# A change to a kernel

A Trainium2 kernel in raw Bass. Each change is traced through the code before it is run; then its result is given, and at the end why.

## The inputs

From the reference program:

~~~python
kernel_name = 'mk_vit_tower_postln_d2_tok_img768_r4_0d3096'
~~~

The reference program's inputs, by name, type and shape:

~~~text
x: float32 [64, 96, 96, 3]
L0_tok_W_proj: float32 [768, 192]
L0_tok_b_proj: float32 [192]
L0_tok_pos_table: float32 [36, 192]
L0_attn_W_Q: float32 [12, 192, 64]
L0_attn_b_Q: float32 [12, 64]
L0_attn_W_K: float32 [12, 192, 64]
L0_attn_b_K: float32 [12, 64]
L0_attn_W_V: float32 [12, 192, 64]
L0_attn_b_V: float32 [12, 64]
L0_attn_W_O: float32 [12, 64, 192]
L0_attn_b_O: float32 [192]
L0_ffn_gumbel_weights: float32 [3]
L0_ffn_n1l_g: float32 [192]
L0_ffn_n1l_b: float32 [192]
L0_ffn_n1s_g: float32 [192]
L0_ffn_n1s_b: float32 [192]
L0_ffn_w_qkv: float32 [192, 576]
L0_ffn_w_proj: float32 [192, 192]
L0_ffn_b_proj: float32 [192]
L0_ffn_n2l_g: float32 [192]
L0_ffn_n2l_b: float32 [192]
L0_ffn_n2s_g: float32 [192]
L0_ffn_n2s_b: float32 [192]
L0_ffn_w_fc1: float32 [192, 768]
L0_ffn_b_fc1: float32 [768]
L0_ffn_w_fc2: float32 [768, 192]
L0_ffn_b_fc2: float32 [192]
L1_attn_w_qkv: float32 [576, 192]
L1_attn_b_qkv: float32 [576]
L1_attn_w_proj: float32 [192, 192]
L1_attn_b_proj: float32 [192]
L1_ffn_router_w: float32 [192, 8]
L1_ffn_w_gate: float32 [8, 192, 192]
L1_ffn_w_up: float32 [8, 192, 192]
L1_ffn_w_down: float32 [8, 192, 192]
L1_ffn_ws_gate: float32 [192, 768]
L1_ffn_ws_up: float32 [192, 768]
L1_ffn_ws_down: float32 [768, 192]
L1_ffn_sg_w: float32 [192, 1]
L1_ffn_sg_b: float32 [1]
~~~

## The kernel

This version passes the check below. Parts that the changes do not touch are left out, as marked.

~~~python
from contextlib import ExitStack
import numpy as np
import concourse.bass as bass
import concourse.mybir as mybir
F32 = mybir.dt.float32
F32R = mybir.dt.float32r
U32 = mybir.dt.uint32
ALU = mybir.AluOpType
ACT = mybir.ActivationFunctionType
AX = mybir.AxisListType
P = 128
IMAGES, SIDE, PATCH = 64, 96, 16
SEQ = (SIDE // PATCH) ** 2
TOK = IMAGES * SEQ
D = 192
DB = D - P
PATCH_K = PATCH * PATCH * 3
HEADS = 12
HID = 768
EXPERTS = 8
# ... lines 21 to 23 left out
UNIT = 2 * SEQ
UNITS = 4
TILE = 96
TILES = 3
WIDE = UNITS * UNIT
HB = HEADS // 2
MT = 128
MW = 3 * MT
BANK = 512
STAGED = 3
POS_TILES = 9
NT = TOK // P
RING = 9
# ... lines 37 to 39 left out
class Split:
    def __init__(self, sb, name, n):
        self.n = n
        self.a_hi = sb(name + "_a_hi", [P, n], F32R)
        self.a_lo = sb(name + "_a_lo", [P, n], F32R)
        self.b_hi = sb(name + "_b_hi", [P, n], F32R)
        self.b_lo = sb(name + "_b_lo", [P, n], F32R)
class SplitX:
    def __init__(self, sb, name, n):
# ... lines 49 to 64 stand in the diff
    nc.tensor.matmul(out, x.a_hi[:, toks], w.a_lo[:, cols], start=False, stop=False)
    nc.tensor.matmul(out, x.b[:, toks], w.b_hi[:, cols], start=False, stop=False)
# ... lines 67 to 69 left out
def rows(v, p):
# ... lines 71 to 74 left out
class Sems:
    def __init__(self, nc, prefix, kept):
        self._nc, self._prefix, self._made, self._kept = nc, prefix, {}, kept
# ... lines 78 to 85 left out
def run_stages(nc, ctx, stages):
    block = ctx.enter_context(nc.Block())
    def emit(eng, programs):
        parts = [program(eng) for program in programs]
        for n, part in enumerate(parts):
            following = parts[n + 1] if n + 1 < len(parts) else None
# ... lines 92 to 95 left out
    def _(sp):
        emit(sp, [stage[0] for stage in stages])
    @block.gpsimd
    def _(pool):
# ... lines 100 to 112 left out
class FirstTokens:
    def __init__(self, nc, psum, ident, neg_half, rows_, x, banks, ready, norm=None, room=None):
        self.nc, self.ident, self.neg_half, self.rows, self.ready, self.norm = nc, ident, neg_half, rows_, ready, norm
        self.a_hi, self.a_lo, self.b = (t[:, 0:MW] for t in (x.a_hi, x.a_lo, x.b))
        self.turned_a, self.turned_b = (psum[0:p, b * BANK:b * BANK + MW] for p, b in zip((P, DB), banks))
# ... lines 118 to 122 left out
        self.x_hat = part(0, 3 * D).rearrange("p (t n) -> p t n", t=3)
        self.x_a, self.x_b = part(3 * D, MW), part(3 * D + MW, MW)[0:DB]
        at = 3 * D + 2 * MW
        self.stats = part(at, 18).rearrange("p (t n) -> p t n", t=3)
        self.mean_var = part(at + 18, 6).rearrange("p (t n) -> p t n", t=3)
        self.var, self.rstd = part(at + 24, 3), part(at + 27, 3)
    ROOM = 3 * D + 2 * MW + 30
# ... lines 130 to 155 left out
    def turn(self, pe, S):
        if self.norm is None:
            pe.wait_ge(S[self.ready[0]], self.ready[1])
            of = self.rows
        else:
            pe.wait_ge(S["next_x_hat_ready"], 1)
            of = self.x_hat
        for t in range(3):
            self.nc.tensor.transpose(self.turned_a[:, t * P:(t + 1) * P], of[:, t, 0:P], self.ident[:, :])
            last = self.nc.tensor.transpose(self.turned_b[:, t * P:(t + 1) * P], of[:, t, P:D], self.ident[:, :])
        last.then_inc(S["next_turned"], 1)
    def round(self, act, S):
        nc = self.nc
        act.wait_ge(S["next_turned"], 1)
        if self.norm is not None:
            ga, gb, ba, bb = self.norm
            nc.scalar.activation(self.x_a, self.turned_a, ACT.Identity, bias=ba, scale=ga
                                 ).then_inc(S["next_affine"], 1)
            nc.scalar.activation(self.x_b, self.turned_b, ACT.Identity, bias=bb, scale=gb
                                 ).then_inc(S["next_affine"], 1)
            act.wait_ge(S["next_affine"], 2)
        nc.scalar.activation(self.a_hi, self.x_a, ACT.Copy).then_inc(S["next_rounded"], 1)
        nc.scalar.activation(self.b[0:DB, :], self.x_b, ACT.Copy).then_inc(S["next_rounded"], 1)
    def split(self, dve, S):
# ... lines 180 to 185 stand in the diff
        nc.tensor.matmul(out[:, 0:2 * D], ident[:, :], constants, start=True, stop=True)
def wide_stage(nc, kept, small, psum, ident, neg_half, name, rings, make_following, h_tok, w_q, w_k, w_v, w_o, bias, q_bias, k_bias, out_bias):
    groups, units = TOK // WIDE, TOK // UNIT
    per_group, chunks = units // groups, 6
    steps = units + 3
# ... lines 191 to 207 left out
    with Sems(nc, name, kept) as S, ExitStack() as ctx:
        def sb(nm, shape, dt=F32):
            return ctx.enter_context(nc.sbuf_tensor(f"{name}_{nm}", shape, dt))
        a_hi, a_lo, b_x = rings.a_hi, rings.a_lo, rings.b
# ... lines 212 to 222 left out
        stats, mean_var = sb("stats", [P, NT, 6]), sb("mean_var", [P, NT, 2])
        var_eps, rstd = sb("var_eps", [P, NT]), sb("rstd", [P, NT])
        def bank(b):
            return psum[:, b * BANK:(b + 1) * BANK]
# ... lines 227 to 242 left out
        following = make_following(q[0][:, :, :].rearrange("p c n -> p (c n)"))
        last = per_group * (groups - 1)
# ... lines 245 to 304 left out
            def transpose_x(g):
                if g > 0:
                    pe.wait_ge(S["v_copied"], 2 * tiles_upto(g - 1))
                for n, t in enumerate(new_tiles(g)):
                    nc.tensor.transpose(bank(0)[:, n * P:(n + 1) * P], h_tok[:, t, 0:P], ident[:, :])
                    last = nc.tensor.transpose(bank(1)[0:DB, n * P:(n + 1) * P], h_tok[:, t, P:D], ident[:, :])
                last.then_inc(S["x_transposed"], 1)
# ... lines 312 to 361 left out
            def turn(k):
                pe.wait_ge(S["normalised"], k + 1)
                for p in range(3):
                    if k >= 1:
                        pe.wait_ge(S["turned_copied"], 3 * (k - 1) + p + 1)
                    for n in range(4):
                        last = nc.tensor.transpose(
                            bank(3 + p)[0:UNIT, n * P:n * P + QP],
                            prob_x[k % 2][:, 4 * p + n, :, :].rearrange("p a n -> p (a n)"), ident[0:QP, 0:QP])
                    last.then_inc(S["turned"], 1)
# ... lines 372 to 545 left out
            def sum_up(k):
                dve.wait_ge(S["exp_done"], k + 1)
                dve.wait_ge(S["recip_ready"], k)
                nc.vector.tensor_reduce(row_sum[:, :], prob[k % 3][:, :, :], axis=AX.X, op=ALU.add
                                        ).then_inc(S["sum_ready"], 1)
                dve.wait_ge(S["sum_ready"], k + 1)
                if k < 2:
                    dve.wait_ge(S["recip_cleared"], k + 1)
                else:
                    dve.wait_ge(S["normalised"], k - 1)
                nc.vector.reciprocal(recip[k % 2][0:64, :, 0], row_sum[0:64, :])
                nc.vector.reciprocal(recip[k % 2][64:QP, :, 1], row_sum[64:QP, :]).then_inc(S["recip_ready"], 1)
# ... lines 558 to 600 left out
def narrow_stage(nc, S, ctx, psum, ident, neg_half, name, rings, following, h_tok, y_tok, w, out_ws, head_mask, qk_bias, k_bias_by_head,
                 bias_hk, norms, postnorm, side=None):
    groups, units = TOK // WIDE, TOK // UNIT
# ... lines 604 to 614 left out
    last, first_tiles = per_group * (groups - 1), tiles_upto(0)
    def sb(nm, shape, dt=F32):
        return ctx.enter_context(nc.sbuf_tensor(f"{name}_{nm}", shape, dt))
    a_hi, a_lo, b_x = rings.a_hi, rings.a_lo, rings.b
# ... lines 619 to 630 left out
    stats, mean_var = sb("stats", [P, NT, 6]), sb("mean_var", [P, NT, 2])
    var_eps, rstd = sb("var_eps", [P, NT]), sb("rstd", [P, NT])
    if prenorm:
        x_hat = sb("x_hat", [P, RING, D])
# ... lines 635 to 637 left out
    def bank(b):
        return psum[:, b * BANK:(b + 1) * BANK]
# ... lines 640 to 648 left out
        at = (ts[0] % RING) * P
        return slice(at, at + len(ts) * P)
    def group_cols(g):
        at = (g * WIDE) % (RING * P)
# ... lines 653 to 739 left out
        def transpose_x(g):
            pe.wait_ge(S["v_copied"], 3 * g)
            ts = new_tiles(g)
            if prenorm:
                pe.wait_ge(S["x_hat_ready"], g)
            for n, t in enumerate(ts):
                tok = x_hat[:, t % RING, :] if prenorm else h_tok[:, t, :]
                nc.tensor.transpose(bank(0)[:, n * P:(n + 1) * P], tok[:, 0:P], ident[:, :])
                last = nc.tensor.transpose(bank(1)[0:DB, n * P:(n + 1) * P], tok[:, P:D], ident[:, :])
            last.then_inc(S["x_transposed"], 1)
# ... lines 750 to 796 left out
        def turn(k):
            pe.wait_ge(S["normalised"], k + 1)
            if k >= 2:
                pe.wait_ge(S["turned_copied"], k - 1)
            flat = prob[k % 3][:, :, :].rearrange("p h n -> p (h n)")
            for n in range(4):
                last = nc.tensor.transpose(bank(4 + k % 2)[0:3 * SEQ, n * P:n * P + QP],
                                           flat[:, n * 3 * SEQ:(n + 1) * 3 * SEQ], ident[0:QP, 0:QP])
            last.then_inc(S["turned"], 1)
# ... lines 806 to 974 left out
    def vector(dve):
# ... lines 976 to 1023 left out
        def take_scores(k):
# ... lines 1025 to 1034 left out
            else:
                nc.vector.tensor_reduce(mx, ps, axis=AX.X, op=ALU.max).then_inc(S["max_done"], 1)
                dve.wait_ge(S["max_done"], k + 1)
                ins = nc.vector.tensor_tensor(pr, ps, mx.rearrange("p (h a) -> p h a", a=1)
                                              .to_broadcast([QP, HEADS, SEQ]), ALU.subtract)
                ins.then_inc(S["shifted"], 1)
        def sum_up(k):
            dve.wait_ge(S["exp_done"], k + 1)
            dve.wait_ge(S["recip_ready"], k)
            nc.vector.tensor_reduce(row_sum[:, :], prob[k % 3][:, :, :], axis=AX.X, op=ALU.add
                                    ).then_inc(S["sum_ready"], 1)
            dve.wait_ge(S["sum_ready"], k + 1)
            if k >= 2:
                dve.wait_ge(S["normalised"], k - 1)
            nc.vector.reciprocal(recip[k % 2][:, :], row_sum[:, :]).then_inc(S["recip_ready"], 1)
        def add_residual(t):
            dve.wait_ge(S["out_done"], t + 1)
            ins = nc.vector.tensor_tensor(y_tok[:, t, :], out_ps, h_tok[:, t, :], ALU.add)
# ... lines 1053 to 1055 left out
            dve.wait_ge(S["attn_added"], t + 1)
            nc.vector.bn_stats(stats[:, t, :], y_tok[:, t, :]).then_inc(S["stats_ready"], 1)
            wait_apart(dve, S["stats_ready"], t + 1)
            nc.vector.bn_aggr(mean_var[:, t, :], stats[:, t, :]).then_inc(S["mean_ready"], 1)
# ... lines 1060 to 1062 left out
        def post_norm(t):
            if postnorm:
                dve.wait_ge(S["rstd_ready"], t + 1)
                nc.vector.tensor_scalar(y_tok[:, t, :], y_tok[:, t, :], mean_var[:, t, 0:1], rstd[:, t:t + 1],
                                        ALU.subtract, ALU.mult).then_inc(S["y_ready"], 1)
# ... lines 1068 to 1070 left out
            pre_stat(1)
            pre_norm(1)
        for k in range(steps):
# ... lines 1074 to 1084 stand in the diff
            if j == 2 and g + 1 < groups:
                mask_keys_b(g + 1)
# ... lines 1087 to 1104 left out
def mlp_stage(nc, S, ctx, front, side, psum, ident, neg_half, name, xs, after, h_tok, x_tok, n_iter, w_up, b_up, w_dn, g, b_dn, b_dn_s,
              norm_large, norm_small, sorted_rows, pads_written):
    def sb(nm, shape, dt=F32):
        return ctx.enter_context(nc.sbuf_tensor(f"{name}_{nm}", shape, dt))
    w_dn_s = [sb(f"w_dn_s{n}", [P, HID // P, D // (n + 1)]) for n in range(3)]
    parts = [([(D, w_dn)], b_dn, norm_large),
             ([(D // (n + 1), w_dn_s[n]) for n in range(3)], b_dn_s, norm_small)]
    chunks = HID // P
    share = n_iter // len(parts)
# ... lines 1114 to 1119 stand in the diff
                body(part, j, (part, j + 1))
# ... lines 1121 to 1128 stand in the diff
    var_eps, rstd = sb("var_eps", [MT, 3]), sb("rstd", [MT, 3])
    def bank(b):
        return psum[:, b * BANK:(b + 1) * BANK]
# ... lines 1132 to 1138 stand in the diff
        sp.dma_start(pads[:, :, D:D + 2], pad_ids[:, :, :]).then_inc(pads_written, 16)
        sp.wait_ge(pads_written, 32)
    def gpsimd(pool):
# ... lines 1142 to 1145 left out
        def make_residual(i, part):
            out_bias = parts[part][1]
            pool.wait_ge(S["residual_ready"], i)
            pool.wait_ge(front["attn_added"], NT)
            now = slice(3 * i, 3 * i + 3)
            pool.wait_ge(S["mlp_added"], 3 * i)
# ... lines 1152 to 1162 left out
        def body(part, j, following):
# ... lines 1164 to 1166 left out
            if following:
                pool.wait_ge(S["x_hat_ready"], min(i + 2, n_iter - 1))
                make_residual(i + 1, following[0])
            if i + 3 < n_iter:
# ... lines 1171 to 1177 stand in the diff
        pre_pow(1)
        yield "head"
        pre_pow(2)
        make_residual(0, 0)
        over_iterations(pool, body)
    def tensor(pe):
# ... lines 1184 to 1271 stand in the diff
                gelu(part, j, range(per_iter[part]))
            if following:
                round_x(*following)
            else:
                after.round(act, S)
# ... lines 1277 to 1280 left out
    def vector(dve):
# ... lines 1282 to 1291 left out
        def pre_norm(i):
            p = i % 2
            dve.wait_ge(S["pre_rstd_ready"], i)
            if i >= 2:
                dve.wait_ge(S["x_transposed"], i - 1)
            for t in range(3):
                last = nc.vector.tensor_scalar(x_hat[:, t, :], x_tok[:, 3 * i + t, :], pre_mv[:, p, t, 0:1],
                                               pre_rstd[:, p, t:t + 1], ALU.subtract, ALU.mult)
            last.then_inc(S["x_hat_ready"], 1)
# ... lines 1301 to 1315 stand in the diff
            dve.wait_ge(S["down_done"], n)
            if t == 0:
                dve.wait_ge(S["residual_ready"], i + 1)
            nc.vector.tensor_tensor(h_tok[:, 3 * i + t, :], bank(3 + t)[:, 0:D], residual[:, t, :], ALU.add
                                    ).then_inc(S["mlp_added"], 1)
            dve.wait_ge(S["mlp_added"], n)
            nc.vector.bn_stats(stats[:, t, :], h_tok[:, 3 * i + t, :]).then_inc(S["stats_ready"], 1)
            wait_apart(dve, S["stats_ready"], n)
            nc.vector.bn_aggr(mean_var[:, t, :], stats[:, t, :]).then_inc(S["mean_ready"], 1)
# ... lines 1325 to 1327 left out
        def post_norm(i, t):
            dve.wait_ge(S["rstd_ready"], 3 * i + t + 1)
            nc.vector.tensor_scalar(h_tok[:, 3 * i + t, :], h_tok[:, 3 * i + t, :], mean_var[:, t, 0:1], rstd[:, t:t + 1],
                                    ALU.subtract, ALU.mult).then_inc(S["y_ready"], 1)
# ... lines 1332 to 1349 left out
        def scale_down():
            side.down_landed(dve)
# ... lines 1352 to 1357 stand in the diff
        pre_norm(1)
        dve.wait_ge(front["attn_added"], 9)
        pre_stat(2)
        yield "head"
        dve.wait_ge(front["attn_added"], NT)
        over_iterations(dve, body)
    return sync, gpsimd, tensor, scalar, vector
def moe_stage(nc, kept, psum, ident, neg_half, name, rings, h_rows, rows_2, dst, w_gu, w_router, sg_bias, w_dn_shared,
# ... lines 1366 to 1373 left out
    with Sems(nc, name, kept) as S, ExitStack() as ctx:
        def sb(nm, shape, dt=F32):
            return ctx.enter_context(nc.sbuf_tensor(f"{name}_{nm}", shape, dt))
# ... lines 1377 to 1388 left out
        both = sb("both", [P, NT + 1, EXPERTS])
# ... lines 1390 to 1397 left out
        at_f, at = sb("at_f", [1, SLOT_TILES]), sb("at", [1, SLOT_TILES], U32)
# ... lines 1399 to 1404 left out
        hid = [part(idle[1], (2 + n) * D, D) for n in range(2)]
# ... lines 1406 to 1408 left out
        stats, mean_var = picked[:, :, 0:6], picked[:, :, 6:8]
        var_eps, rstd = sb("var_eps", [P, NT]), sb("rstd", [P, NT])
        minus_mean, shift = slot_f[:, 0, :], slot_f[:, 1, :]
        def bank(b):
            return psum[:, b * BANK:(b + 1) * BANK]
# ... lines 1414 to 1517 left out
            def transpose_x(i):
                if i >= 2:
                    pe.wait_ge(S["x_split"], i - 1)
                for t in range(3):
                    nc.tensor.transpose(bank(6)[:, t * P:(t + 1) * P], h_rows[:, 3 * i + t, 0:P], ident[:, :])
                    last = nc.tensor.transpose(bank(7)[0:DB, t * P:(t + 1) * P], h_rows[:, 3 * i + t, P:D],
                                               ident[:, :])
                last.then_inc(S["x_transposed"], 1)
# ... lines 1526 to 1961 left out
def split_views(w, at, n, width=None, pad=None):
# ... lines 1963 to 1965 left out
    cols = src[:, first:first + n]
    return cols.rearrange("p (h e) -> p h e", e=width) if width else cols
def remainder_weight_jobs(nc, which, eng, S, stage_a, stage_b, jobs):
    for j, (_, n, parts) in enumerate(jobs):
# ... lines 1970 to 1977 left out
    dram, n, _ = jobs[j]
# ... lines 1979 to 1985 left out
    _, n, parts = jobs[j]
# ... lines 1987 to 1990 left out
        for first, count, views, width in parts:
# ... lines 1992 to 1994 left out
def embed_stage(nc, kept, following, psum, name, patches_t, tok_w, pos_rows, b_rows, h_tok, jobs, prepare):
    chunks, banks = PATCH_K // P, 6
    batches = [[0], [1]] + [[t, t + 1] for t in range(2, NT, 2)]
    with Sems(nc, name, kept) as S, ExitStack() as ctx:
        def sb(nm, shape, dt=F32):
            return ctx.enter_context(nc.sbuf_tensor(f"{name}_{nm}", shape, dt))
# ... lines 2001 to 2043 left out
        def _(dve):
# ... lines 2045 to 2060 left out
        def _(act):
# ... lines 2062 to 2071 left out
        def _(pool):
            prep["gpsimd"](pool)
            remainder_weight_jobs(nc, nc.gpsimd, pool, S, stage_a, stage_b, jobs)
class SideWeights:
    def __init__(self, nc, S, sb, name, parts, loads):
        self.nc, self.S, self.parts, self.loads, self.steps = nc, S, parts, loads, len(parts)
# ... lines 2078 to 2083 stand in the diff
    def down_landed(self, eng):
        eng.wait_ge(self.S["down_loaded"], 16 * len(self.loads))
    def split_done(self, eng, steps):
        eng.wait_ge(self.S["split"], 2 * steps)
    def load_step(self, sp, i):
        if i >= 2:
# ... lines 2090 to 2095 stand in the diff
    def round_step(self, act, i):
# ... lines 2097 to 2114 stand in the diff
PADS = 4
def build(nc, x, tok_w, tok_b, pos, wq1, wk1, wv1, w_qkv2, w_fc1, w_fc2, w_qkv3, columns_dram,
          vectors_dram, w_out_dram, w_gu_dram, w_router_dram, w_down, ws_down, sorted_rows, results, out):
    top, kept, late_kept = ExitStack(), [], []
# ... lines 2119 to 2121 left out
    with top:
        def sb(nm, shape, dt=F32):
            return top.enter_context(nc.sbuf_tensor(nm, shape, dt))
        psum = top.enter_context(nc.psum_tensor("psum", [P, 8 * BANK], F32))
        ident = sb("ident", [P, P])
        h_rows = sb("h_rows", [P, NT, ROW])
        h_tok = h_rows[:, :, 0:D]
        neg_half = sb("neg_half", [P, TILES])
        columns, vectors = sb("columns", [P, 45]), sb("vectors", [P, 3 * D + 4])
        norm_a, norm_b = columns[:, 0:8], columns[0:DB, 8:16]
        q_bias1, k_bias1, bv_cols1, b_up2 = (columns[:, 16 + 6 * n:22 + 6 * n] for n in range(4))
        qk_bias3, bv_cols3 = columns[:, 40:43], columns[:, 43:45]
        out_bias1, out_bias3 = (vectors[:, n * D:(n + 1) * D] for n in range(2))
        b_dn2 = vectors[:, 2 * D:3 * D]
# ... lines 2136 to 2142 left out
        w_qkv3_split = Split(sb, "w_qkv3", 3 * D)
        rings = SplitX(sb, "ring", RING * P)
        with ExitStack() as early:
            def esb(nm, shape, dt=F32):
# ... lines 2147 to 2153 stand in the diff
            def fsb(nm, shape, dt=F32):
                return first.enter_context(nc.sbuf_tensor(nm, shape, dt))
# ... lines 2156 to 2163 left out
            def prepare(S, ssb):
# ... lines 2165 to 2222 left out
                def vector(dve):
# ... lines 2224 to 2238 left out
                    for t, b in ((out_bias1, 3), (out_bias3, 4)):
                        dve.wait_ge(S["value_bias_done"], b - 2)
                        nc.vector.tensor_tensor(t[:, :], psum[:, b * BANK:b * BANK + D], t[:, :],
                                                ALU.add).then_inc(S["out_biases_ready"], 1)
                def load_columns(sp):
                    sp.dma_start(columns[:, :], columns_dram).then_inc(S["columns_loaded"], 16)
# ... lines 2245 to 2256 left out
            first_of_attn1 = FirstTokens(nc, psum, ident, neg_half, h_tok, rings, (6, 7), ("embedded", 3))
            embed_stage(nc, kept, first_of_attn1, psum, "embed", x, tok_w.rearrange("(c p) n -> p c n", p=P), pos, rows(tok_b, P),
                        h_tok, jobs, prepare)
# ... lines 2260 to 2274 stand in the diff
                    ExitStack() as ctx:
                parts = [(w_up2, w_fc1, at, D) for at in range(0, HID, D)]
                parts += [(w_qkv3_split, w_qkv3, at, D) for at in range(0, 3 * D, D)] + [(w_router, w_router_dram, 0, 10)]
                side2 = SideWeights(nc, S_side, esb, "side2", parts,
                                    [(w_dn2[:, :, :], w_fc2.rearrange("(c p) n -> p c n", p=P))])
                attn2 = narrow_stage(nc, S2, ctx, psum, ident, neg_half, "attn2", rings, first_of_mlp, h_tok, x1_tok,
# ... lines 2281 to 2287 stand in the diff
        w_gu = Split(sb, "w_gu", 2 * HID + 2 * EH)
        w_dn_shared = sb("w_dn_shared", [P, 6, D])
        w_dn = sb("w_dn", [P, EXPERTS, 2, D])
        with ExitStack() as late:
            def lsb(nm, shape, dt=F32):
                return late.enter_context(nc.sbuf_tensor(nm, shape, dt))
# ... lines 2294 to 2310 left out
def kernel(x, L0_tok_W_proj, L0_tok_b_proj, L0_tok_pos_table, L0_attn_W_Q, L0_attn_b_Q, L0_attn_W_K,
# ... lines 2312 to 2330 left out
    def narrow_columns(w):
        q, k, v = (np.asarray(w)[..., n * D:(n + 1) * D] for n in range(3))
        v = v.reshape(v.shape[:-1] + (4, 3, 16))
        v = np.moveaxis(v, -2, -3).reshape(v.shape[:-3] + (D,))
        return np.concatenate([q[..., 0:P], k[..., 0:P], q[..., P:D], k[..., P:D], v], axis=-1)
    w_o2_rows = by_group(L0_ffn_w_proj)
    w_o2_rows[0, 48] = np.asarray(L0_ffn_b_proj)
    norms = np.stack([np.asarray(v) for v in (L0_ffn_n1l_g, L0_ffn_n1l_b, L0_ffn_n1s_g, L0_ffn_n1s_b,
                                              L0_ffn_n2l_g, L0_ffn_n2l_b, L0_ffn_n2s_g, L0_ffn_n2s_b)], 1)
    b_qk3 = narrow_columns(L1_attn_b_qkv)[0:3 * P].reshape(3, P)
    b_v3 = np.asarray(L1_attn_b_qkv)[2 * D:3 * D]
    host = {
        "x": patches.reshape(PATCH_K // P, P, NT, P).transpose(2, 1, 0, 3),
        "tok_w": L0_tok_W_proj, "tok_b": L0_tok_b_proj,
# ... lines 2345 to 2354 stand in the diff
            L0_attn_b_O, L1_attn_b_proj, L0_ffn_b_fc2, L0_ffn_gumbel_weights, L1_ffn_sg_b)]),
        "w_out_dram": np.concatenate([np.asarray(L0_attn_W_O).reshape(HID // P, P, D),
                                      w_o2_rows, by_group(np.asarray(L1_attn_w_proj).T)]),
        "w_gu_dram": np.concatenate([np.asarray(L1_ffn_ws_gate), np.asarray(L1_ffn_ws_up),
                                     np.concatenate([np.asarray(L1_ffn_w_gate), np.asarray(L1_ffn_w_up)], axis=2)
                                    .transpose(1, 0, 2).reshape(D, -1)], axis=1),
        "w_router_dram": np.concatenate([np.asarray(L1_ffn_router_w)] + 2 * [np.asarray(L1_ffn_sg_w)],
                                        axis=1),
# ... lines 2363 to 2377 left out
~~~

## The check

Each version is built for the chip and then run in the instruction-level simulator with its race detector on. The run must end, and the outputs must be finite and agree with the reference within bounds. A version can fail by a data race, a semaphore race, a deadlock, NaN or inf, wrong values, a read of memory that it has not written, or a refusal by the build. The simulator fills memory that was never written with NaN and refuses most reads of bytes that still belong to an earlier tile.

## Change 1, to the kernel above

~~~diff
--- before.py
+++ after.py
@@ -49,16 +49,29 @@
         self.a_hi = sb(name + "_a_hi", [P, n], F32R)
         self.a_lo = sb(name + "_a_lo", [P, n], F32R)
         self.b = sb(name + "_b", [P, n], F32R)
+class GroupedWeights:
+    def __init__(self, sb, name, n):
+        self.n = n
+        self.first_hi, self.first_lo = sb(name + "_first_hi", [P, n], F32R), sb(name + "_first_lo", [P, n], F32R)
+        self.mid = sb(name + "_mid", [TILE, n], F32R)
+        self.last_hi, self.last_lo = sb(name + "_last_hi", [TILE, n], F32R), sb(name + "_last_lo", [TILE, n], F32R)
+class GroupedX:
+    def __init__(self, sb, name, n):
+        self.first, self.mid = sb(name + "_first", [P, n], F32R), sb(name + "_mid", [TILE, n], F32R)
+        self.last_hi, self.last_lo = sb(name + "_last_hi", [TILE, n], F32R), sb(name + "_last_lo", [TILE, n], F32R)
+def group_by_x(nc, out, w, cols, x, group):
+    pairs = (((w.first_hi, x.first), (w.first_lo, x.first)), ((w.mid, x.mid),),
+             ((w.last_hi, x.last_hi), (w.last_hi, x.last_lo), (w.last_lo, x.last_hi)))[group]
+    for n, (weights, toks) in enumerate(pairs):
+        last = nc.tensor.matmul(out, weights[:, cols], toks[:, :], start=(group == 0 and n == 0),
+                                stop=(group == 2 and n == 2), skip_group_check=True)
+    return last
 def weight_by_x(nc, out, w, cols, x, toks):
     nc.tensor.matmul(out, w.a_hi[:, cols], x.a_hi[:, toks], start=True, stop=False)
     nc.tensor.matmul(out, w.a_hi[:, cols], x.a_lo[:, toks], start=False, stop=False)
     nc.tensor.matmul(out, w.a_lo[:, cols], x.a_hi[:, toks], start=False, stop=False)
     nc.tensor.matmul(out, w.b_hi[:, cols], x.b[:, toks], start=False, stop=False)
     return nc.tensor.matmul(out, w.b_lo[:, cols], x.b[:, toks], start=False, stop=True)
-def weight_by_x_head(nc, out, w, cols, x, toks, k):
-    nc.tensor.matmul(out, w.a_hi[0:k, cols], x.a_hi[0:k, toks], start=True, stop=False)
-    nc.tensor.matmul(out, w.a_hi[0:k, cols], x.a_lo[0:k, toks], start=False, stop=False)
-    return nc.tensor.matmul(out, w.a_lo[0:k, cols], x.a_hi[0:k, toks], start=False, stop=True)
 def x_by_weight(nc, out, x, toks, w, cols):
     nc.tensor.matmul(out, x.a_hi[:, toks], w.a_hi[:, cols], start=True, stop=False)
     nc.tensor.matmul(out, x.a_lo[:, toks], w.a_hi[:, cols], start=False, stop=False)
@@ -180,6 +193,43 @@
         dve.wait_ge(S["next_rounded"], 2)
         self.nc.vector.tensor_tensor(self.a_lo, self.x_a, self.a_hi.bitcast(F32), ALU.subtract)
         self.nc.vector.tensor_tensor(self.b[DB:P, :], self.x_b, self.b[0:DB, :].bitcast(F32), ALU.subtract
+                                     ).then_inc(S["next_split"], 1)
+class FirstGroupedTokens(FirstTokens):
+    ROOM = 3 * D + 2 * MW + 30
+    def __init__(self, nc, psum, ident, neg_half, rows_, x, banks, ready, norm, room):
+        self.nc, self.ident, self.neg_half, self.rows, self.ready, self.norm = nc, ident, neg_half, rows_, ready, norm
+        self.x = x
+        self.turned_a, self.turned_b = (psum[0:TILE, b * BANK:b * BANK + MW] for b in banks)
+        self.x_hat = room[:, 0:3 * D].rearrange("p (t n) -> p t n", t=3)
+        self.x_a, self.x_b = room[0:TILE, 3 * D:3 * D + MW], room[0:TILE, 3 * D + MW:3 * D + 2 * MW]
+        at = 3 * D + 2 * MW
+        self.stats = room[:, at:at + 18].rearrange("p (t n) -> p t n", t=3)
+        self.mean_var = room[:, at + 18:at + 24].rearrange("p (t n) -> p t n", t=3)
+        self.var, self.rstd = room[:, at + 24:at + 27], room[:, at + 27:at + 30]
+    def turn(self, pe, S):
+        pe.wait_ge(S["next_x_hat_ready"], 1)
+        for t in range(3):
+            self.nc.tensor.transpose(self.turned_a[:, t * P:(t + 1) * P], self.x_hat[:, t, 0:TILE], self.ident[:, :])
+            last = self.nc.tensor.transpose(self.turned_b[:, t * P:(t + 1) * P], self.x_hat[:, t, TILE:D],
+                                            self.ident[:, :])
+        last.then_inc(S["next_turned"], 1)
+    def round(self, act, S):
+        nc, x = self.nc, self.x
+        act.wait_ge(S["next_turned"], 1)
+        ga, gb, ba, bb = self.norm
+        nc.scalar.activation(self.x_a, self.turned_a, ACT.Identity, bias=ba, scale=ga).then_inc(S["next_affine"], 1)
+        nc.scalar.activation(self.x_b, self.turned_b, ACT.Identity, bias=bb, scale=gb).then_inc(S["next_affine"], 1)
+        act.wait_ge(S["next_affine"], 2)
+        nc.scalar.activation(x.first[0:DB, :], self.x_a[0:DB], ACT.Copy).then_inc(S["next_rounded"], 1)
+        nc.scalar.activation(x.mid[DB:TILE, :], self.x_a[DB:TILE], ACT.Copy).then_inc(S["next_rounded"], 1)
+        nc.scalar.activation(x.last_hi[:, :], self.x_b, ACT.Copy).then_inc(S["next_rounded"], 1)
+        nc.scalar.activation(x.mid[0:32, :], self.x_a[DB:TILE], ACT.Copy).then_inc(S["next_rounded"], 1)
+    def split(self, dve, S):
+        x = self.x
+        dve.wait_ge(S["next_rounded"], 3)
+        self.nc.vector.tensor_tensor(x.first[DB:P, :], self.x_a[0:DB], x.first[0:DB, :].bitcast(F32), ALU.subtract)
+        self.nc.vector.tensor_tensor(x.mid[32:DB, :], self.x_a[DB:TILE], x.mid[DB:TILE, :].bitcast(F32), ALU.subtract)
+        self.nc.vector.tensor_tensor(x.last_lo[:, :], self.x_b, x.last_hi[:, :].bitcast(F32), ALU.subtract
                                      ).then_inc(S["next_split"], 1)
 def keep_going(nc, out, ident, constants, times):
     for _ in range(times):
@@ -1074,11 +1124,9 @@
             if k > last + 4:
                 yield "tail"
             g, j = k // per_group, k % per_group
-            if 1 <= k <= units and bias_hk is None:
-                sum_up(k - 1)
             if k < units:
                 take_scores(k)
-            if 1 <= k <= units and bias_hk is not None:
+            if 1 <= k <= units:
                 sum_up(k - 1)
             if j == 0 and g + 1 < groups:
                 split_x(g + 1)
@@ -1114,6 +1162,12 @@
     per_iter = [chunks * len(branches) for branches, _, _ in parts]
     def before(part, j):
         return share * sum(per_iter[:part]) + per_iter[part] * j
+    def group_of(n):
+        return n % 9 // 3
+    def chunk_of(n):
+        return 3 * (n // 9) + n % 3
+    def hid_step(n):
+        return hid[:, n % chunks, :]
     def over_iterations(eng, body):
         for part in range(len(parts)):
             for j in range(share - 1):
@@ -1121,8 +1175,9 @@
             body(part, share - 1, (part + 1, 0) if part + 1 < len(parts) else None)
     pad_zeros, pad_ids = sb("pad_zeros", [P, ROW]), sb("pad_ids", [P, SLOT_TILES, 2])
     x_hat, residual = sb("x_hat", [MT, 3, D]), sb("residual", [MT, 3, D])
-    x_aff_a, x_aff_b = sb("x_aff_a", [P, MW]), sb("x_aff_b", [DB, MW])
-    hid = [sb(f"hid{p}", [P, chunks, MW]) for p in range(2)]
+    x_aff_a, x_aff_b = sb("x_aff_a", [TILE, MW]), sb("x_aff_b", [TILE, MW])
+    w_dn_wide = sb("w_dn_wide", [P, D])
+    hid = sb("hid", [P, chunks, MW])
     pre_stats, stats = sb("pre_stats", [MT, 3, 6]), sb("stats", [MT, 3, 6])
     pre_mv, mean_var = sb("pre_mv", [MT, 2, 3, 2]), sb("mean_var", [MT, 3, 2])
     pre_var, pre_rstd = sb("pre_var", [MT, 2, 3]), sb("pre_rstd", [MT, 2, 3])
@@ -1132,7 +1187,7 @@
     def sync(sp):
         yield "head"
         pads = sorted_rows.rearrange("(j p) n -> p j n", p=P)
-        sp.wait_ge(S["pad_rows_ready"], 3)
+        sp.wait_ge(S["pad_rows_ready"], 4)
         sp.dma_start(pads, pad_zeros[:, :].rearrange("p (j n) -> p j n", j=1).to_broadcast([P, SLOT_TILES, ROW])
                      ).then_inc(pads_written, 16)
         sp.wait_ge(pads_written, 16)
@@ -1171,7 +1226,8 @@
                 pre_pow(i + 3)
         nc.gpsimd.memset(pad_zeros[:, :], 0.0).then_inc(S["pad_rows_ready"], 1)
         nc.gpsimd.memset(pad_ids[:, :, :], 0.0).then_inc(S["pad_rows_ready"], 1)
-        pool.wait_ge(S["pad_rows_ready"], 2)
+        nc.gpsimd.memset(w_dn_wide[:, :], 0.0).then_inc(S["pad_rows_ready"], 1)
+        pool.wait_ge(S["pad_rows_ready"], 3)
         nc.gpsimd.iota(pad_ids[:, :, 0:1].bitcast(U32), pattern=[[P, SLOT_TILES], [0, 1]], base=2 * TOK,
                        channel_multiplier=1).then_inc(S["pad_rows_ready"], 1)
         yield "head"
@@ -1184,88 +1240,111 @@
         def transpose_x(i):
             pe.wait_ge(S["x_hat_ready"], i)
             for t in range(3):
-                nc.tensor.transpose(bank(6)[:, t * MT:(t + 1) * MT], x_hat[:, t, 0:P], ident[:, :])
-                last = nc.tensor.transpose(bank(7)[0:DB, t * MT:(t + 1) * MT], x_hat[:, t, P:D],
+                nc.tensor.transpose(bank(6)[0:TILE, t * MT:(t + 1) * MT], x_hat[:, t, 0:TILE], ident[:, :])
+                last = nc.tensor.transpose(bank(7)[0:TILE, t * MT:(t + 1) * MT], x_hat[:, t, TILE:D],
                                            ident[:, :])
             last.then_inc(S["x_transposed"], 1)
+        def group_ready(i, group):
+            if i >= 1 and group == 0:
+                pe.wait_ge(S["x_split"], 3 * i - 2)
+            elif i >= 1 and group == 1:
+                pe.wait_ge(S["x_split"], 3 * i - 1)
+                pe.wait_ge(S["x_rounded"], 4 * i - 1)
+            elif i >= 1:
+                pe.wait_ge(S["x_split"], 3 * i)
         def front_done():
             pe.wait_ge(front["shifted"], TOK // UNIT)
             pe.wait_ge(front["turned_copied"], TOK // UNIT)
             pe.wait_ge(front["z_copied"], TOK // UNIT)
             pe.wait_ge(front["attn_added"], NT)
-        def up(part, j, br, of=range(HID // P)):
-            i, first = part * share + j, before(part, j)
-            kept = parts[part][0][br][0]
+        def up(j, of=range(HID // P)):
             for c in of:
-                n = br * chunks + c
-                if i == 0 and n == 0:
+                if j == 0 and c == 0:
                     pe.wait_ge(front["next_split"], 1)
+                    pe.wait_ge(front["next_rounded"], 4)
                     side.split_done(pe, HID // D)
-                elif i == 0 and n == 2:
+                elif j == 0 and c == 2:
                     pe.wait_ge(front["shifted"], TOK // UNIT)
-                if n == 0 and i >= 1:
-                    pe.wait_ge(S["x_split"], i)
-                    pe.wait_ge(S["gelu_done"], first)
-                elif n >= 3:
-                    pe.wait_ge(S["gelu_done"], first + n - 2)
-                out, cols = bank(n % 3)[:, 0:MW], slice(c * P, (c + 1) * P)
-                if kept == D:
-                    ins = weight_by_x(nc, out, w_up, cols, xs, slice(0, MW))
-                else:
-                    ins = weight_by_x_head(nc, out, w_up, cols, xs, slice(0, MW), kept)
-                ins.then_inc(S["up_done"], 1)
-        def down(part, j, br):
-            i, first = part * share + j, before(part, j)
-            branches = parts[part][0]
-            w = branches[br][1]
-            if br == 0 and i == 0:
+                if before(0, j) + c >= 3:
+                    pe.wait_ge(S["gelu_done"], before(0, j) + c - 2)
+                out, cols = bank(c % 3)[:, 0:MW], slice(c * P, (c + 1) * P)
+                for group in range(3):
+                    if c == 0:
+                        group_ready(j, group)
+                    last = group_by_x(nc, out, w_up, cols, xs, group)
+                last.then_inc(S["up_done"], 1)
+        def down(j):
+            if j == 0:
                 side.down_landed(pe)
-            if br == 0:
-                pe.wait_ge(S["mlp_added"], 3 * i)
-            if part == 1 and j == 0:
-                pe.wait_ge(S["down_scaled"], br + 1)
-            final = br == len(branches) - 1
+            pe.wait_ge(S["mlp_added"], 3 * j)
             for t in range(3):
                 for c in range(chunks):
                     if t == 0:
-                        pe.wait_ge(S["gelu_done"], first + br * chunks + c + 1)
-                    last = nc.tensor.matmul(bank(3 + t)[:, 0:w.shape[2]],
-                                            hid[br % 2][:, c, t * MT:(t + 1) * MT], w[:, c, :],
-                                            start=(br == 0 and c == 0), stop=(final and c == chunks - 1))
+                        pe.wait_ge(S["gelu_done"], before(0, j) + c + 1)
+                    last = nc.tensor.matmul(bank(3 + t)[:, 0:D], hid[:, c, t * MT:(t + 1) * MT], w_dn[:, c, :],
+                                            start=(c == 0), stop=(c == chunks - 1))
+                last.then_inc(S["down_done"], 1)
+        def up_group(j, k):
+            for n in range(3 * k, 3 * k + 3):
+                pe.wait_ge(S["gelu_done"], before(1, j) + n - 2)
+                if n % 3 == 0 and n < 9:
+                    group_ready(share + j, group_of(n))
+                group_by_x(nc, bank(n % 3)[:, 0:MW], w_up, slice(chunk_of(n) * P, chunk_of(n) * P + P), xs,
+                           group_of(n)).then_inc(S["up_done"], 1)
+        def down_group(j, k):
+            i, final = share + j, k == 5
+            pe.wait_ge(S["gelu_done"], before(1, j) + 3 * k + 3)
+            if j == 0 and k == 0:
+                pe.wait_ge(S["down_scaled"], 4)
+            for t in range(3):
+                if k == 0:
+                    pe.wait_ge(S["mlp_added"], 3 * (i - 1) + t + 1)
+                for n in range(3 * k, 3 * k + 3):
+                    w = w_dn_wide[:, :] if n == 0 else w_dn_s[2 - group_of(n)][:, chunk_of(n), :]
+                    last = nc.tensor.matmul(bank(3 + t)[:, 0:w.shape[1]], hid_step(n)[:, t * MT:(t + 1) * MT], w,
+                                            start=(n == 0), stop=(n == 17), skip_group_check=True)
                 if final:
                     last.then_inc(S["down_done"], 1)
         def body(part, j, following):
-            branches = len(parts[part][0])
-            if part > 0 or j > 0:
-                up(part, j, 0)
-            for br in range(1, branches):
-                up(part, j, br)
-                down(part, j, br - 1)
+            if part == 0:
+                if j > 0:
+                    up(j)
+                transpose_x(j + 1)
+                down(j)
+                return
+            for k in range(6):
+                up_group(j, k)
+                if k == 0 and j > 0:
+                    down_group(j - 1, 5)
+                elif 1 <= k < 5:
+                    down_group(j, k - 1)
             if following:
-                transpose_x(part * share + j + 1)
+                transpose_x(share + j + 1)
             else:
-                pe.wait_ge(S["x_split"], part * share + j)
                 after.turn(pe, S)
-            down(part, j, branches - 1)
+            down_group(j, 4)
+            if not following:
+                down_group(j, 5)
         for c in range(0, chunks, 2):
-            up(0, 0, 0, (c, c + 1))
+            up(0, (c, c + 1))
             yield "head"
         front_done()
         over_iterations(pe, body)
         keep_going(nc, bank(0), ident, w_dn[:, 0:2, :], 3)
     def scalar(act):
         def round_x(part, j):
-            act.wait_ge(S["x_transposed"], part * share + j)
-            ga, gb, ba, bb = parts[part][2]
-            nc.scalar.activation(xs.a_hi[:, :], bank(6)[:, 0:MW], ACT.Identity, bias=ba, scale=ga
-                                 ).then_inc(S["x_rounded"], 1)
-            nc.scalar.activation(xs.b[0:DB, :], bank(7)[0:DB, 0:MW], ACT.Identity, bias=bb, scale=gb
-                                 ).then_inc(S["x_rounded"], 1)
+            i = part * share + j
+            act.wait_ge(S["x_affine"], 2 * i - 1)
+            nc.scalar.activation(xs.first[0:DB, :], x_aff_a[0:DB, :], ACT.Copy).then_inc(S["x_rounded"], 1)
+            nc.scalar.activation(xs.mid[DB:TILE, :], x_aff_a[DB:TILE, :], ACT.Copy).then_inc(S["x_rounded"], 1)
+            nc.scalar.activation(xs.mid[0:32, :], x_aff_a[DB:TILE, :], ACT.Copy).then_inc(S["x_rounded"], 1)
+            act.wait_ge(S["x_affine"], 2 * i)
+            nc.scalar.activation(xs.last_hi[:, :], x_aff_b[:, :], ACT.Copy).then_inc(S["x_rounded"], 1)
         def gelu(part, j, of):
             for n in of:
                 act.wait_ge(S["up_done"], before(part, j) + n + 1)
-                c = n % chunks
-                nc.scalar.activation(hid[(n // chunks) % 2][:, c, :], bank(n % 3)[:, 0:MW], ACT.Gelu,
+                c = chunk_of(n) if part == 1 else n
+                nc.scalar.activation(hid_step(n), bank(n % 3)[:, 0:MW], ACT.Gelu,
                                      bias=b_up[:, c:c + 1]).then_inc(S["gelu_done"], 1)
         def body(part, j, following):
             if part > 0 or j > 0:
@@ -1301,15 +1380,20 @@
         def split_x(part, j):
             i = part * share + j
             ga, gb, ba, bb = parts[part][2]
-            dve.wait_ge(S["x_rounded"], 2 * i)
-            nc.vector.tensor_scalar(x_aff_a[:, :], bank(6)[:, 0:MW], ga, ba, ALU.mult, ALU.add
+            dve.wait_ge(S["x_transposed"], i)
+            nc.vector.tensor_scalar(x_aff_a[:, :], bank(6)[0:TILE, 0:MW], ga, ba, ALU.mult, ALU.add
                                     ).then_inc(S["x_affine"], 1)
-            nc.vector.tensor_scalar(x_aff_b[:, :], bank(7)[0:DB, 0:MW], gb, bb, ALU.mult, ALU.add
+            nc.vector.tensor_scalar(x_aff_b[:, :], bank(7)[0:TILE, 0:MW], gb, bb, ALU.mult, ALU.add
                                     ).then_inc(S["x_affine"], 1)
             dve.wait_ge(S["x_affine"], 2 * i)
-            nc.vector.tensor_tensor(xs.a_lo[:, :], x_aff_a[:, :], xs.a_hi[:, :].bitcast(F32),
-                                    ALU.subtract)
-            nc.vector.tensor_tensor(xs.b[DB:P, :], x_aff_b[:, :], xs.b[0:DB, :].bitcast(F32),
+            dve.wait_ge(S["x_rounded"], 4 * i - 3)
+            nc.vector.tensor_tensor(xs.first[DB:P, :], x_aff_a[0:DB, :], xs.first[0:DB, :].bitcast(F32),
+                                    ALU.subtract).then_inc(S["x_split"], 1)
+            dve.wait_ge(S["x_rounded"], 4 * i - 2)
+            nc.vector.tensor_tensor(xs.mid[32:DB, :], x_aff_a[DB:TILE, :], xs.mid[DB:TILE, :].bitcast(F32),
+                                    ALU.subtract).then_inc(S["x_split"], 1)
+            dve.wait_ge(S["x_rounded"], 4 * i)
+            nc.vector.tensor_tensor(xs.last_lo[:, :], x_aff_b[:, :], xs.last_hi[:, :].bitcast(F32),
                                     ALU.subtract).then_inc(S["x_split"], 1)
         def add_residual(i, t):
             n = 3 * i + t + 1
@@ -1352,6 +1436,9 @@
             for n in range(3):
                 nc.vector.tensor_scalar(w_dn_s[n][:, :, :], w_dn[:, :, 0:D // (n + 1)], g[:, n:n + 1], None,
                                         ALU.mult).then_inc(S["down_scaled"], 1)
+            dve.wait_ge(S["pad_rows_ready"], 3)
+            dve.wait_ge(S["down_scaled"], 3)
+            nc.vector.tensor_copy(w_dn_wide[:, 0:D // 3], w_dn_s[2][:, 0, :]).then_inc(S["down_scaled"], 1)
         dve.wait_ge(front["attn_added"], 6)
         pre_stat(1)
         yield "head"
@@ -2078,6 +2165,12 @@
         widest = max(n for _, _, _, n in parts)
         self.raw_a = [sb(f"{name}_raw_a{p}", [P, widest]) for p in range(2)]
         self.raw_b = [sb(f"{name}_raw_b{p}", [P, widest]) for p in range(2)]
+        grouped = [n for w, _, _, n in parts if isinstance(w, GroupedWeights)]
+        self.raw_mid = [sb(f"{name}_raw_mid{p}", [TILE, max(grouped)]) for p in range(2)] if grouped else None
+    def rounded_upto(self, i):
+        return sum(3 if self.is_grouped(n) else 2 for n in range(i + 1))
+    def is_grouped(self, i):
+        return isinstance(self.parts[i][0], GroupedWeights)
     def load_down(self, sp):
         for dst, src in self.loads:
             sp.dma_start(dst, src).then_inc(self.S["down_loaded"], 16)
@@ -2090,6 +2183,10 @@
             sp.wait_ge(self.S["split"], 2 * (i - 1))
         _, dram, at, n = self.parts[i]
         cols, loaded = slice(at, at + n), self.S[f"raw_loaded{i % 2}"]
+        if self.is_grouped(i):
+            for raw, first, count in ((self.raw_a, 0, P), (self.raw_mid, P, TILE), (self.raw_b, P + TILE, TILE)):
+                sp.dma_start(raw[i % 2][0:count, 0:n], dram[first:first + count, cols]).then_inc(loaded, 16)
+            return
         sp.dma_start(self.raw_a[i % 2][:, 0:n], dram[0:P, cols]).then_inc(loaded, 16)
         for half in range(2):
             sp.dma_start(self.raw_b[i % 2][half * DB:(half + 1) * DB, 0:n], dram[P:D, cols]).then_inc(loaded, 16)
@@ -2097,18 +2194,38 @@
         nc, (w, _, at, n) = self.nc, self.parts[i]
         cols = slice(at, at + n)
         act.wait_ge(self.S[f"raw_loaded{i % 2}"], 48 * (i // 2 + 1))
+        if self.is_grouped(i):
+            nc.scalar.activation(w.mid[:, cols], self.raw_mid[i % 2][:, 0:n], ACT.Copy).then_inc(self.S["rounded"], 1)
+            nc.scalar.activation(w.first_hi[:, cols], self.raw_a[i % 2][:, 0:n], ACT.Copy).then_inc(self.S["rounded"], 1)
+            nc.scalar.activation(w.last_hi[:, cols], self.raw_b[i % 2][0:TILE, 0:n], ACT.Copy
+                                 ).then_inc(self.S["rounded"], 1)
+            return
         nc.scalar.activation(w.a_hi[:, cols], self.raw_a[i % 2][:, 0:n], ACT.Copy).then_inc(self.S["rounded"], 1)
         nc.scalar.activation(w.b_hi[:, cols], self.raw_b[i % 2][:, 0:n], ACT.Copy).then_inc(self.S["rounded"], 1)
     def split_a(self, pool, i):
         nc, (w, _, at, n) = self.nc, self.parts[i]
         cols = slice(at, at + n)
+        if self.is_grouped(i):
+            nc.gpsimd.memset(w.first_lo[:, cols].bitcast(F32), 0.0).then_inc(self.S["low_cleared"], 1)
+            pool.wait_ge(self.S["rounded"], self.rounded_upto(i))
+            nc.gpsimd.tensor_tensor(w.last_lo[:, cols], self.raw_b[i % 2][0:TILE, 0:n], w.last_hi[:, cols].bitcast(F32),
+                                    ALU.subtract).then_inc(self.S["split"], 1)
+            return
         nc.gpsimd.memset(w.b_lo[:, cols].bitcast(F32), 0.0).then_inc(self.S["low_cleared"], 1)
-        pool.wait_ge(self.S["rounded"], 2 * i + 2)
+        pool.wait_ge(self.S["rounded"], self.rounded_upto(i))
         nc.gpsimd.tensor_tensor(w.a_lo[:, cols], self.raw_a[i % 2][:, 0:n], w.a_hi[:, cols].bitcast(F32),
                                 ALU.subtract).then_inc(self.S["split"], 1)
     def split_b(self, pool, i):
         nc, (w, _, at, n) = self.nc, self.parts[i]
         cols = slice(at, at + n)
+        if self.is_grouped(i):
+            low = slice(0, TILE - DB)
+            nc.gpsimd.tensor_tensor(w.mid[low, cols], self.raw_mid[i % 2][low, 0:n], w.mid[low, cols].bitcast(F32),
+                                    ALU.subtract)
+            pool.wait_ge(self.S["low_cleared"], i + 1)
+            nc.gpsimd.tensor_tensor(w.first_lo[0:DB, cols], self.raw_a[i % 2][0:DB, 0:n],
+                                    w.first_hi[0:DB, cols].bitcast(F32), ALU.subtract).then_inc(self.S["split"], 1)
+            return
         pool.wait_ge(self.S["low_cleared"], i + 1)
         nc.gpsimd.tensor_tensor(w.b_lo[0:DB, cols], self.raw_b[i % 2][0:DB, 0:n], w.b_hi[0:DB, cols].bitcast(F32),
                                 ALU.subtract).then_inc(self.S["split"], 1)
@@ -2147,7 +2264,6 @@
                 return early.enter_context(nc.sbuf_tensor(nm, shape, dt))
             w_o2, w_o2s = esb("w_o2", [P, 2, D]), esb("w_o2s", [P, 2, D])
             w_qkv2_split = Split(esb, "w_qkv2", 3 * D)
-            w_up2 = Split(esb, "w_up2", HID)
             w_dn2 = esb("w_dn2", [P, 6, D])
             b_dn2s = esb("b_dn2s", [P, D])
             first = early.enter_context(ExitStack())
@@ -2260,15 +2376,19 @@
             def norm_cols(n):
                 return (norm_a[:, n:n + 1], norm_b[:, n:n + 1], norm_a[:, n + 1:n + 2],
                         norm_b[:, n + 1:n + 2])
+            def grouped_norm_cols(n):
+                return (columns[0:TILE, n:n + 1], columns[0:TILE, 8 + n:9 + n], columns[0:TILE, n + 1:n + 2],
+                        columns[0:TILE, 9 + n:10 + n])
             def first_of_attn2(room):
                 return FirstTokens(nc, psum, ident, neg_half, h_tok, rings, (0, 1), ("y_ready", 3), norm_cols(0), room)
             wide_stage(nc, kept, later, psum, ident, neg_half, "attn1", rings, first_of_attn2, h_tok, w_q1, w_k1, w_v1, w_o1, bias1, q_bias1,
                        k_bias1, out_bias1)
             first.close()
+            w_up2 = GroupedWeights(esb, "w_up2", HID)
             x1_tok = esb("x1_tok", [P, NT, D])
-            mlp_x, room = SplitX(esb, "mlp_x", MW), esb("room", [P, FirstTokens.ROOM])
-            first_of_mlp = FirstTokens(nc, psum, ident, neg_half, x1_tok, mlp_x, (0, 1), ("attn_added", 3),
-                                       norm_cols(4), room)
+            mlp_x, room = GroupedX(esb, "mlp_x", MW), esb("room", [P, FirstTokens.ROOM])
+            first_of_mlp = FirstGroupedTokens(nc, psum, ident, neg_half, x1_tok, mlp_x, (0, 1), ("attn_added", 3),
+                                              grouped_norm_cols(4), room)
             first_of_attn3 = FirstTokens(nc, psum, ident, neg_half, h_tok, rings, (6, 7), ("y_ready", 3))
             first_of_moe = FirstTokens(nc, psum, ident, neg_half, h_tok, rings, (0, 1), ("y_ready", 3))
             with Sems(nc, "attn2", kept) as S2, Sems(nc, "mlp", kept) as S_mlp, Sems(nc, "side2", kept) as S_side, \
@@ -2281,7 +2401,7 @@
                                      w_qkv2_split, [w_o2, w_o2s], head_mask, None, None, None,
                                      [norm_cols(0), norm_cols(2)], False, side2)
                 mlp = mlp_stage(nc, S_mlp, ctx, S2, side2, psum, ident, neg_half, "mlp", mlp_x, first_of_attn3, h_tok, x1_tok,
-                                TOK // MW, w_up2, b_up2, w_dn2, g, b_dn2, b_dn2s[:, :], norm_cols(4), norm_cols(6),
+                                TOK // MW, w_up2, b_up2, w_dn2, g, b_dn2, b_dn2s[:, :], grouped_norm_cols(4), grouped_norm_cols(6),
                                 sorted_rows, pads_written)
                 run_stages(nc, ctx, [attn2, mlp])
             release(nc, kept)
@@ -2345,10 +2465,12 @@
         "pos": np.tile(np.asarray(L0_tok_pos_table), (POS_TILES * P // SEQ, 1)).reshape(POS_TILES, P, D)
                  .transpose(1, 0, 2),
         "wq1": flat(L0_attn_W_Q), "wk1": flat(L0_attn_W_K), "wv1": flat(L0_attn_W_V),
-        "w_qkv2": narrow_columns(L0_ffn_w_qkv), "w_fc1": L0_ffn_w_fc1, "w_fc2": L0_ffn_w_fc2,
+        "w_qkv2": narrow_columns(L0_ffn_w_qkv), "w_fc1": np.concatenate([np.asarray(L0_ffn_w_fc1)[a:b] for a, b in (
+            (0, DB), (0, DB), (DB, TILE), (DB, TILE), (DB, TILE), (TILE, D))]), "w_fc2": L0_ffn_w_fc2,
         "w_qkv3": narrow_columns(np.asarray(L1_attn_w_qkv).T),
         "columns_dram": np.concatenate(
-            [norms[0:P], np.concatenate([norms[P:D], np.zeros_like(norms[0:DB])]),
+            [norms[0:P], np.concatenate([np.concatenate([norms[P:D, 0:4], np.zeros_like(norms[0:DB, 0:4])]),
+                                         np.concatenate([norms[TILE:D, 4:8], np.zeros_like(norms[0:32, 4:8])])], axis=1),
              by_chunk(L0_attn_b_Q), by_chunk(L0_attn_b_K), by_chunk(L0_attn_b_V), by_chunk(L0_ffn_b_fc1)]
             + [b_qk3.T, by_group(b_v3).T], axis=1),
         "vectors_dram": np.concatenate([np.asarray(v) for v in (
~~~

### Trace

1. Hunks in order.
   - GroupedWeights, GroupedX and group_by_x are added; weight_by_x_head goes.
   - FirstGroupedTokens is added: two 96-row transposes, four `next_rounded` increments, one `next_split`.
   - narrow_stage: take_scores(k) now always precedes sum_up(k-1).
   - mlp_stage: helpers; x_aff_a/b become [96, MW]; w_dn_wide is added; hid becomes one buffer of six slots; `pad_rows_ready` 3 becomes 4.
   - PE body: part 1 runs as 18 steps with up_group/down_group on banks 0-2 and 3-5. round_x and split_x get new counts. scale_down gains a fourth `down_scaled`.
   - SideWeights gains raw_mid and rounded_upto.
   - build and kernel: w_up2 is moved, columns and w_fc1 repacked.

2. Weight rows. The new w_fc1 stacks source rows 0-63 twice, 64-95 three times, 96-191 once: 128 + 96 + 96 = 320. load_step reads from 0 (128 rows), 128 (96) and 224 (96), ending at 320. Three DMAs give 48, matching `48 * (i // 2 + 1)`.

3. Does the split sum contain every product? Weights: first_hi is hi,hi; first_lo is lo in 0-63 and zero above (memset). x.first is hi,lo. The products are hi·hi, hi·lo, lo·hi, and zero times lo. w.mid is lo,hi,hi after split_b; x.mid is hi ([0:32]), lo ([32:64]), hi ([64:96]). The last rows have three explicit pairs. Complete.

4. SideWeights ordering. ACT gives 3 `rounded` per grouped part, 2 otherwise, and rounded_upto sums exactly that: 3, 6, 9, 12, 14, ... split_a waits before split_b rewrites mid[0:32] in place with identical access patterns. The mid subtraction has no increment, but the later first_lo one does. Could `split` fire before mid is written? Every Q7 core takes instructions in FIFO order and completion joins all eight, so the later increment covers it. first_lo follows its memset by `low_cleared` i+1. raw reuse waits `2 * (i - 1)`, two per part still, and split_a's wait puts the ACT reads behind it too. PE's split_done for 4 steps covers all columns.

5. Front tokens. ACT order: first hi, mid[64:96], last_hi, mid[0:32]. split waits 3, covering the three tiles DVE reads as hi. The fourth ACT write goes to mid[0:32] while DVE writes mid[32:64]: disjoint partitions. PE waits `next_split` 1 and `next_rounded` 4, so the unfenced fourth write is closed. Paired DVE inputs share starts (0/0, 64/64, 0/0), so the quadrant hazard the Trainium skill gives for VectorE does not arise.

6. Norm columns. grouped_norm_cols(4) reads columns 4, 12, 5, 13. Columns 12-15 hold norms[96:192, 4:8] plus 32 zero rows, 128 in all; columns 8-11 remain the old packing for norm_cols(0) and (2). Right values for both users.

7. split_x/round_x counts, i=1: DVE makes `x_affine` 1, 2. ACT waits 1, makes `x_rounded` 1, 2, 3, waits 2, makes 4. DVE waits 1, 2, 4 before its three subtractions and makes `x_split` 1, 2, 3. group_ready(1): group 0 waits 1, group 1 waits 2 and `x_rounded` 3, group 2 waits 3. At i=5: 13, 14 with 19, 15; the producers agree. Overwrite of xs: ACT writes it only after `x_affine`, which follows `x_transposed` for that i, and PE issues that after every up matmul of i-1. Matmuls complete in order, so it is safe. x_aff is overwritten only after `x_rounded` 4(i-1) was seen by DVE itself.

8. Banks 6 and 7: the wait before after.turn was removed. Does another line hold the DVE read? up_group(j, 0) to (j, 2) pass group_ready up to `x_split` 3i, which follows both tensor_scalar reads. Yes, for after.turn and transpose_x alike.

9. Up banks. share is 3 and per_iter is 6 and 18, so before(1, 0)=18. n=0 waits gelu 16, freeing index 15 (bank 0, c=3). n=3 waits 19: index 18, step 0, has read bank 0, then group 1 adds onto that bank. n=17 waits 33, step 14. n=0 of the next iteration waits 34, step 15. No read meets a write in one bank; the Trainium skill allows a synchronised read of a partial sum. start is only at groups 0, n = 0-2 and 9-11, resetting banks for chunks 0-2 and 3-5.

10. hid slots are n % 6. Gelu 6 writes slot 0 after up_done of step 6, issued after down_group(j, 0) read slot 0. Gelu 15 needs up_group 5; down_group(j, 3) with steps 9-11 was issued at k=4. Next iteration, gelu 0 (slot 0) needs down_group 4 (steps 12-14), issued at the end of the old body; gelu 3 needs down_group 5, issued after up_group(j+1, 0) and before up_group(j+1, 1). All closed by PE order. Part 0: down(j) precedes up(j+1).

11. Down sums. n=0 uses w_dn_wide, 192 columns with start=True, so all columns of banks 3-5 are initialised; groups 0, 1, 2 then add widths 64, 96, 192 from w_dn_s[2], [1], [0]. That pairs prefixes 64/96/192 of x with the right scaled weights. Who writes w_dn_wide? Pool memset (`pad_rows_ready` 3, with iota only afterwards as 4), then DVE copy after `down_scaled` 3; PE waits 4. sync waits 4 for the iota. Clean.

12. Bank 3+t reuse: k=0 waits `mlp_added` 3(i-1)+t+1, hence DVE has read the old sum. Three `down_done` per iteration, at k=5 in part 1.

13. Deadlock question: down_group(j, 5) now comes after up_group(j+1, 0), which waits `x_split`. DVE must do split_x(i+1) before add_residual(i). The DVE body that fixes this order is left out. What is printed: PE transposes the next x before the last down work, and ACT's round_x follows only the gelus, so nothing in split_x needs `down_done`. If DVE splits first, the chain runs; a reversed order would hang. Open on an unseen line.

14. End: the last body runs after.turn (`y_ready` 3, long met), then down_group 4 and 5. down_group 5 waits all 18 gelus, so keep_going on bank 0 meets no reader.

15. take_scores before sum_up: sum_up(k-1) waits `exp_done` k, from scores taken one step before; prob has three slots, and slot k%3 needs only k-3, summed at step k-2. The same order already served the branch with bias_hk. take_scores' own waits are partly left out.

16. Space. Grouped w_up2 15360 against 12288; mlp_x +1536; raw_mid +1536; w_dn_wide +768; hid -9216. Net -2304 bytes, and the earlier stage loses 12288. w_up2 is allocated after first.close(), as x1_tok is, and is named only in later printed lines.

17. Weighing: every printed count, slot and bank closes. The riskiest new access is gelu overwriting the single hid buffer, closed by `act.wait_ge(S["up_done"], before(part, j) + n + 1)` with the PE order of step 10. The residual doubt is the unseen DVE order of step 13. A pass is the forecast.

Verdict before the run: it passes the check (chance of passing: 77 in 100).

### Result

The version passed the check. It also gave the right result on a Trainium2 chip.

## Why change 1 passed

A near version failed with a data race:

~~~text
RaceCondition: Serialization hazard (Pool instruction with Q7 core 4 reading SBUF partitions 64-79 then Pool instruction with Q7 core 0 reading SBUF partitions 64-79): the earlier instruction is Pool instruction #146 and engine Pool is only synchronized with Pool instructions through #142 when the current instruction issues; two Q7 cores both reading, or both writing, the same 16 SBUF partitions at the same time can corrupt data and hang the Pool engine (seen on trn2 hardware). Make the Pool engine wait for the earlier instruction's completion before it issues the current one.
Earlier instruction:
[cut]
~~~

From that version to this one:

~~~diff
--- before.py
+++ after.py
@@ -2220,5 +2220,5 @@
         cols = slice(at, at + n)
         if self.is_grouped(i):
-            low = slice(DB, TILE)
+            low = slice(0, TILE - DB)
             nc.gpsimd.tensor_tensor(w.mid[low, cols], self.raw_mid[i % 2][low, 0:n], w.mid[low, cols].bitcast(F32),
                                     ALU.subtract)
~~~

The fragile place is the Pool order in `SideWeights`. `split_a` subtracts into `w.last_lo` over 96 partitions from 0, so its core 4 handles partitions 64-79. `split_b` then works on `w.mid` with no Pool wait between them in the printed methods. The line that keeps this right is `low = slice(0, TILE - DB)`: the subtraction starts at partition 0 and covers 32 rows, so cores 0 and 1 take partitions 0-31, the same cores that took them in the previous instruction, each in its own order.

The near version had `low = slice(DB, TILE)`. Pool cores are counted from the operand's start partition, so core 0 then read 64-79 while core 4 could still be reading those partitions. The message names exactly that pair of cores and partitions.

The skill page adds that consecutive Pool instructions are no barrier between cores.

The sum suits the layout: `w.mid` holds lo, hi, hi against hi, lo, hi in `x.mid`. The following `first_lo` subtraction also starts at 0.

The trace in hindsight. Recounted steps hold; none is false. The deciding place was in step 4, which closed the `w.mid` subtraction by FIFO order, the join of all eight cores and the later increment. That covers completion, but it never asks which core serves which partition, the risk the near version met; the start at 0 went unnoticed as a safeguard. Steps 2, 3, 7 and 9 to 12 do close the counts, slots and banks. Step 13 left the order of DVE's body open on unprinted lines, and step 15 leaned partly on left-out waits in `take_scores`; the pass shows no hang or race there in the simulator, and the chip run gave the right result.

To carry over. When consecutive Pool compute instructions have no completion wait between them, compare their operands' start partitions: a different start can put another Q7 core on the same 16 partitions, even if no bytes are shared.
